# A change to a kernel

A Trainium2 kernel in raw Bass. Each change is traced through the code before it is run; then its result is given, and at the end why.

## The inputs

From the reference program:

~~~python
kernel_name = 'mk_seq_preln_d2_jaxref_r8_461a20'
~~~

The reference program's inputs, by name, type and shape:

~~~text
L0_attn_resid_pre: float32 [2, 1024, 256]
L0_attn_Wq: float32 [2048, 256]
L0_attn_Wk: float32 [2048, 256]
L0_attn_Wv: float32 [2048, 256]
L0_attn_Wo: float32 [256, 2048]
L0_ffn_w_gate_up: float32 [2048, 256]
L0_ffn_w_proj: float32 [256, 1024]
L1_attn_in_proj_weight: float32 [1024, 256]
L1_attn_conv1d_weight: float32 [512, 4]
L1_attn_x_proj_weight: float32 [160, 512]
L1_attn_dt_proj_weight: float32 [512, 128]
L1_attn_dt_proj_bias: float32 [512]
L1_attn_A_log: float32 [512, 16]
L1_attn_D: float32 [512]
L1_attn_out_proj_weight: float32 [256, 512]
L1_ffn_w_gate: float32 [256, 1024]
L1_ffn_w_up: float32 [256, 1024]
L1_ffn_w_down: float32 [1024, 256]
~~~

## The kernel

This version passes the check below. Parts that the changes do not touch are left out, as marked.

~~~python
import math
from contextlib import ExitStack
import numpy as np
import concourse.bass as bass
from concourse import mybir
F32 = mybir.dt.float32
F32R = mybir.dt.float32r
BF16 = mybir.dt.bfloat16
ACT = mybir.ActivationFunctionType
ALU = mybir.AluOpType
AX_X = mybir.AxisListType.X
P = 128
BANK = 512
B, S, D = 2, 1024, 256
KD = D // P
TILES = S // P
H, DH = 16, 128
PAIRS = H // 2
LAST_PAIR = B * PAIRS - 1
F = 4 * D
KF = F // P
GROUP = 64
DI, DN, DR, DC = 512, 16, 128, 4
DT = DI // P
RING = 4
# ... lines 26 to 34 left out
def program(nc, x_in, slopes_in, wqk_in, wv_in, wo_in, wgu0_in, wp0_in, win_in, wx_in, wdt_in,
            wout_in, vec_in, alog_in, wgu1_in, wdn1_in, out):
    ctx = ExitStack()
    with ctx:
        def sem(name):
            return ctx.enter_context(nc.semaphore(name))
        def dram(name, shape, dt):
            return nc.dram_tensor(name, shape, dt).ap()
        def place(stack, name, shape, dt=F32):
            return stack.enter_context(nc.sbuf_tensor(name, shape, dt))
        x = place(ctx, "x", [P, B * TILES, D])
        ident = place(ctx, "ident", [P, P])
# ... lines 47 to 57 left out
        skip_d = vecs[:, DT * (DC + 1):DT * (DC + 2)]
        ps = ctx.enter_context(nc.psum_tensor("ps", [P, 8, BANK], F32))
        bc_dram = dram("bc_dram", (B * 2 * DN, S), F32)
        NQ = KD * 2 * F + KF * D
        NGU = KD * 2 * F
        Q_COLS = (NGU // PAIRS, (NQ - NGU) // PAIRS)
        Q_MAX = max(Q_COLS)
        LOW_BLOCKS, HIGH_BLOCKS = 10, 26
        PLACES = 3
        mem = ExitStack()
# ... lines 68 to 110 left out
        def causal_row(k):
            u, qt = k // 8, k % 8
            at = qt * (qt + 1) // 2 + (HIGH_BLOCKS * u if qt >= 4 else 0)
# ... lines 114 to 119 left out
        sel_mem.close()
        late = ExitStack()
        diag_mem = ExitStack()
        m_dB1 = place(diag_mem, "m_dB1", [P, DN, P])
        diag_mem.close()
        win_hi = place(late, "win_hi", [P, KD, 2 * DI], F32R)
        win_lo = place(late, "win_lo", [P, KD, 2 * DI], F32R)
        wx_hi = place(late, "wx_hi", [P, DT, DR + 2 * DN], F32R)
# ... lines 128 to 135 stand in the diff
        m_xh1 = place(late, "m_xh1", [P, KD, S], F32R)
        m_xl1 = place(late, "m_xl1", [P, KD, S], F32R)
        raw_rest = place(late, "raw_rest", [P, NQ - 2 * KD * S])
        mem = ExitStack()
        gu_hi = place(mem, "gu_hi", [P, KD, 2 * F], F32R)
        gu_lo = place(mem, "gu_lo", [P, KD, 2 * F], F32R)
        dn_hi = place(mem, "dn_hi", [P, KF, D], F32R)
        dn_lo = place(mem, "dn_lo", [P, KF, D], F32R)
        f_mem = ExitStack()
        f_xn = place(f_mem, "f_xn", [P, 2, D])
        f_xh = place(f_mem, "f_xh", [P, 2, D], F32R)
# ... lines 147 to 159 left out
        g_xh = place(mem, "g_xh", [P, 2, KD, BANK], F32R)
        g_xl = place(mem, "g_xl", [P, 2, KD, BANK], F32R)
# ... lines 162 to 166 left out
        mem.close()
        mem = ExitStack()
        m_delta = place(mem, "m_delta", [P, DT, S])
        uy_mem = ExitStack()
        m_u = place(uy_mem, "m_u", [P, DT, S])
        m_y = place(uy_mem, "m_y", [P, DT, S])
        uy_mem.close()
        xc_hi = place(mem, "xc_hi", [P, DT, S], F32R)
        xc_lo = place(mem, "xc_lo", [P, DT, S], F32R)
        m_xc = place(mem, "m_xc", [P, DT, S])
# ... lines 177 to 187 stand in the diff
        m_xl0 = place(pre, "m_xl0", [P, KD, S], F32R)
        low_mem = ExitStack()
        m_xp = place(low_mem, "m_xp", [P, 2, DC - 1 + S])
        m_dl_h = place(low_mem, "m_dl_h", [P, S], F32R)
        m_dl_l = place(low_mem, "m_dl_l", [P, S], F32R)
        m_bc = place(low_mem, "m_bc", [2 * DN, S])
        low_mem.close()
        m_l = place(pre, "m_l", [P, DT, S])
        pre.close()
# ... lines 197 to 203 stand in the diff
        m_e = m_uT[:, :, :, :].rearrange("p h t c -> p (h t c)").rearrange("p (e n) -> p e n", n=S)
        m_xn1 = m_uT[:, 0, :, :]
        m_x = ((m_xh0, m_xl0), (m_xh1, m_xl1))
        m_dB = (raw_rest[:, :].rearrange("p (n q) -> p n q", q=P), m_dB1)
        m_zT = m_z[:, :, :].rearrange("p a n -> p (a n)").rearrange("p (h t c) -> p h t c", h=2, c=2 * P)
        m_yT = m_xc[:, :, :].rearrange("p a n -> p (a n)").rearrange("p (h t c) -> p h t c", h=2, c=2 * P)
        m_da = m_y
        m_uB = m_u[:, :, :].rearrange("p a n -> p (a n)").rearrange("p (r t c) -> p r t c", r=2, c=2 * P)
        m_xn = m_u[:, 0:2, :].rearrange("p a n -> p (a n)").rearrange("p (t d) -> p t d", d=D)
        ends = {e: sem(f"{e}_phases") for e in ("sp", "pe", "act", "dve", "pool")}
        seen = sem("seen")
        x_first, x_in_s, const_in = sem("x_first"), (sem("x_in0"), sem("x_in1")), sem("const_in")
# ... lines 216 to 236 left out
        (g_stat, g_mv, g_eps, g_rstd, g_xn_s, g_xt, g_xh_s, g_xl_s, g_gu, g_silu, g_hd, g_absd, g_step, g_sp, g_hh_s,
         g_hl_s, g_dn, g_res) = (
            sem(n) for n in (
                "g_stat", "g_mv", "g_eps", "g_rstd", "g_xn_ready", "g_xt_full", "g_xh_ready", "g_xl_ready",
                "g_gu_full", "g_silu", "g_h_done", "g_abs_done", "g_step", "g_sparse", "g_hh_ready", "g_hl_ready",
                "g_dn_full", "g_res"))
# ... lines 243 to 255 stand in the diff
        def phase_end(eng, me, number):
            eng.drain().then_inc(ends[me], 1)
            for other in ends:
                if other != me:
                    eng.wait_ge(ends[other], number)
        def passes(exact_weights=False):
            return ((0, 0), (1, 0)) if exact_weights else ((0, 0), (0, 1), (1, 0))
        def s_bank(n):
            return 2 * (n % 2)
        def unit(b, half, it, v, e):
            return it * (2 * RING) + ((2 * b + half) * HALF_UNITS + 2 * v + e)
        def pair(b, half, it, v):
            return it * RING + ((2 * b + half) * (HALF_UNITS // 2) + v)
        def y_block(t, e):
            return ps[:, t // 2, (t % 2) * 2 * P + e * P:(t % 2) * 2 * P + (e + 1) * P]
        def y_bank(b, e):
            if e < 2:
                return 4 + 2 * e
            return (6, 4)[e - 2] if b < B - 1 else (2, 0)[e - 2]
# ... lines 275 to 303 left out
        def _(sp):
# ... lines 305 to 360 left out
            at = 0
# ... lines 362 to 400 left out
        def pe_free(pe, p, pos, begin=False, last=False):
# ... lines 402 to 418 left out
        def pe_qk(pe, p, b, m, pos):
            pe.wait_ge(w_lo_s, p + 1)
            u, kind = m // 2, m % 2
            for c in range(2):
                bank = ps[:, s_bank(pos) + c, :]
                seq = [(a, w, k) for a, w in passes() for k in range(KD)]
# ... lines 425 to 429 left out
        def pe_qk_half(pe, m, c):
            u, kind = m // 2, m % 2
            seq = [(a, w, k) for a, w in passes() for k in range(KD)]
# ... lines 433 to 437 left out
        def pe_v(pe, p, b, m, bank):
            pe.wait_ge(wv_lo_s, p + 1)
            for t in range(4):
                tok = (4 * m + t) * P
                cols = ps[:, bank + t // 2, (t % 2) * 2 * DH:(t % 2 + 1) * 2 * DH]
                seq = [(a, w, k) for a, w in passes() for k in range(KD)]
# ... lines 444 to 474 left out
        def pe_transposes(pe, p, idx):
# ... lines 476 to 479 left out
            for r in range(r0, 4):
                at = causal_row(8 * u + 4 * g + r)[0] + j * P
# ... lines 482 to 498 left out
        def pe_out(pe, p, m, pos):
            pe.wait_ge(wo_lo_s, p + 1)
            pe.wait_ge(z_read, p * 4 + (3 + m + 2))
            for t in range(4):
                tok = (4 * m + t) * P
                cols = ps[:, s_bank(pos) + t // 2, (t % 2) * D:(t % 2 + 1) * D]
                seq = [(a, w, u) for u in range(2) for a, w in passes()]
# ... lines 506 to 606 left out
        def pe_ffn(pe, n_bodies):
# ... lines 608 to 614 left out
            def gate_up(p, j):
                pe.wait_ge(f_xt_lo, p + 1)
                for c in range(2):
                    s = 2 * j + c
                    pe.wait_ge(f_hd, p * 4 + (s + 1))
                    for half in range(2):
                        seq = [(a, w, k) for a, w in passes(True) for k in range(KD)]
# ... lines 622 to 636 left out
            def down(p, j):
                pe.wait_ge(f_ht_lo, p * 4 + (2 * j + 2 + 2))
                pe.wait_ge(f_res, p * 2 + (j + 2))
                seq = [(a, w, k) for a, w in passes(True) for k in range(KF)]
# ... lines 641 to 690 left out
        def pe_sparse(pe):
            def gate_up(u, e, part=0):
# ... lines 693 to 698 left out
                at = (2 * e + u % 2) * P
                for half in range(2):
                    seq = [(a, w, k) for a, w in passes() for k in range(KD)]
# ... lines 702 to 707 left out
            def down(u, t):
# ... lines 709 to 711 left out
                seq = [(e, a, w) for e in range(4) for a, w in passes()]
# ... lines 713 to 742 left out
        def pe_in_proj(pe, b, e, c, bank):
            hi, lo = m_x[b]
            seq = [(a, w, k) for a, w in passes() for k in range(KD)]
# ... lines 746 to 750 left out
        def pe_in_z(pe, b, t, bank):
            hi, lo = m_x[b]
            seq = [(a, w, k) for a, w in passes() for k in range(KD)]
# ... lines 754 to 765 left out
        def pe_mamba_pre(pe, b):
# ... lines 767 to 778 left out
            if b:
                pe.wait_ge(m_o_added, TILES // 2 * b)
# ... lines 781 to 811 left out
            for half in range(2):
# ... lines 813 to 817 left out
                for e in range(2):
                    pe.wait_ge(m_sp, 5 * DT * b + 3 * DT + 2 * (2 * half + e) + 2)
                    for t in range(TILES):
                        mm = nc.tensor.transpose(ps[:, 4 * half + t // 2, (t % 2) * 2 * P + e * P:
                                                    (t % 2) * 2 * P + (e + 1) * P],
# ... lines 823 to 832 stand in the diff
                                             m_uB[:, v % 2, t, e * P:(e + 1) * P], ident[:, :])
                t = TILES - 1
                nc.tensor.matmul(ps[:, 4 + 2 * e + t // 4, (t % 4) * P:(t % 4 + 1) * P],
                                 m_uT[:, half, t, e * P:(e + 1) * P], m_dB[b][:, bass.ds(it * RING + v, 1), :],
                                 start=True, stop=True).then_inc(db_done, 1)
            def add_state(half, it, v, e, end=False):
                pe.wait_ge(hc_done, unit(b, half, it, v, e) + 1)
                for t in range(TILES):
                    mm = nc.tensor.matmul(y_block(t, e), m_h[:, 2 * (v % 2) + e, t * P:(t + 1) * P], ident[:, :],
# ... lines 842 to 853 stand in the diff
            for e in range(2):
                pe.wait_ge(ut1_read, 2 * b + e + 1)
                expand(0, 0, 0, e)
            begin_y(0)
            for v in range(1, RING):
                pe.wait_ge(diag_b, DIAG_POOL * b + v + 1)
                for e in range(2):
                    expand(0, 0, v, e)
                    add_state(0, 0, v - 1, e)
            pe.wait_ge(diag_b, DIAG_POOL * (b + 1))
            pe.wait_ge(diag_b_rest, (DN - DIAG_POOL) * (b + 1))
            with pe.Fori(1, last + 1) as it:
                for v in range(RING):
                    for e in range(2):
                        expand(0, it, v, e)
                        if v:
                            add_state(0, it, v - 1, e)
                        else:
                            add_state(0, it - 1, RING - 1, e)
            for e in range(2):
                expand(1, 0, 0, e)
                add_state(0, last, RING - 1, e, end=True)
# ... lines 876 to 900 stand in the diff
                        expand(1, it, v, e)
                        if v:
                            add_state(1, it, v - 1, e)
                        else:
                            add_state(1, it - 1, RING - 1, e)
            for e in range(2):
# ... lines 907 to 929 stand in the diff
        def _(pe):
            pe.wait_ge(pool_const, 4)
            pe_attention(pe)
# ... lines 933 to 943 left out
            pe.wait_ge(scan_done, 4 + 2 * HALF_UNITS)
            pe_in_x(pe, 1, range(2))
            pe.wait_ge(yz_done, 3)
            pe_mamba_out(pe, 0, (0, 1), range(4))
            pe.wait_ge(yz_done, 4)
            pe_y_turn(pe, 0, 2)
# ... lines 950 to 959 stand in the diff
            pe_mamba_scan(pe, 1)
# ... lines 961 to 967 stand in the diff
            pe_sparse(pe)
        def act_norm(act, n, hi, bank0=0, halves=range(2)):
            for half in halves:
                for k in range(KD):
                    act.wait_ge(n_tp, 4 * n + 2 * half + k + 1)
                    nc.scalar.activation(hi[:, k, half * BANK:(half + 1) * BANK], ps[:, bank0 + 2 * half + k, :],
                                         ACT.Copy).then_inc(n_hi, 1)
        def act_attention(act):
            flat4, flat3 = "p a b c -> p (a b c)", "p a b -> p (a b)"
            def split_qk(p):
                act.wait_ge(w_in, p * 16 + 16)
                nc.scalar.activation(wqk_hi[:, :, :, :].rearrange(flat4), wqk_raw[:, :, :, :].rearrange(flat4),
                                     ACT.Copy).then_inc(w_hi_s, 1)
            def split_v(p):
                act.wait_ge(wv_in_s, p * 16 + 16)
                nc.scalar.activation(wv_hi[:, :, :].rearrange(flat3), wv_raw[:, :, :].rearrange(flat3),
                                     ACT.Copy).then_inc(w_hi_s, 1)
            def split_out(p):
                act.wait_ge(wo_in_s, p * 16 + 16)
                act.wait_ge(o_full, p * 2)
                nc.scalar.activation(wo_hi[:, :, :].rearrange(flat3), wo_raw[:, :, :].rearrange(flat3),
                                     ACT.Copy).then_inc(wo_hi_s, 1)
# ... lines 990 to 999 left out
            def v(p, m, pos):
                act.wait_ge(v_full, p * 2 + (m + 1))
                act.wait_ge(pv_done, p * 24 + (PLACES if m else PLACES - 4))
                nc.scalar.activation(v_hi[:, 4 * m:4 * m + 4, :].rearrange("p t n -> p (t n)"),
                                     ps[:, s_bank(pos):s_bank(pos) + 2, :].rearrange("p a n -> p (a n)"),
                                     ACT.Copy).then_inc(v_split, 1)
# ... lines 1006 to 1009 left out
            def copy(p, k, count, bank):
                at, n = causal_row(k)
# ... lines 1012 to 1014 left out
                nc.scalar.activation(prob[:, at:at + n], flat[:, o:o + n], ACT.Copy).then_inc(s_copied, 1)
            def exps(p, k, order=MASK_ROWS):
                at, n = causal_row(k)
# ... lines 1018 to 1020 left out
            def pts(p, idx):
# ... lines 1022 to 1024 left out
                nc.scalar.activation(turned(pt_hi, edge_hi, idx, r0), ps[:, 4 + idx % 2, r0 * P:BANK],
                                     ACT.Copy).then_inc(pt_split, 1)
            def z(p, u, g):
                act.wait_ge(pv_done, p * 24 + (HALF * u + (12 if g else 4) + PLACES))
                nc.scalar.activation(z_hi[:, u, g * BANK:(g + 1) * BANK], ps[:, 6 + g, :],
                                     ACT.Copy).then_inc(z_split, 1)
# ... lines 1031 to 1172 left out
        def act_ffn_weights(act, chunks):
            for i in chunks:
                whole, hi, _ = weight_chunks()[i]
                nc.scalar.activation(hi, whole, ACT.Copy).then_inc(fw_hi, 1)
# ... lines 1177 to 1231 left out
        def act_sparse_rows_hi(act, q):
            for k in range(KD):
                act.wait_ge(g_xt, 2 * q + k + 1)
                nc.scalar.activation(g_xh[:, q % 2, k, :], turned_rows(q, k), ACT.Copy).then_inc(g_xh_s, 1)
        def act_sparse(act):
# ... lines 1237 to 1250 left out
            def h_hi(u, c):
                toks = slice(c * BANK // 2, (c + 1) * BANK // 2)
                act.wait_ge(g_sp, 2 * u + c + 1)
                nc.scalar.activation(g_hh[:, u % 2, :, toks], g_h[:, u % 2, :, toks], ACT.Copy).then_inc(g_hh_s, 1)
# ... lines 1255 to 1281 left out
            for t in range(2, QUAD):
                act.wait_ge(g_sp, 2 * final + t)
                nc.scalar.activation(g_hh[:, final % 2, :, t * P:(t + 1) * P], g_h[:, final % 2, :, t * P:(t + 1) * P],
                                     ACT.Copy).then_inc(g_hh_s, 1)
        def mamba_weights():
# ... lines 1287 to 1293 stand in the diff
            return parts
        def act_mamba_weights(act):
# ... lines 1296 to 1301 stand in the diff
            if e >= 2:
                act.wait_ge(m_conv, DT * b + e - 1)
            for c in range(2):
                act.wait_ge(m_in_full, 16 * b + 2 * e + c + 1)
                bank = ps[:, in_bank(b, 2 * e + c), :]
                nc.scalar.activation(m_xp[:, e % 2, DC - 1 + c * BANK:DC - 1 + (c + 1) * BANK], bank,
                                     ACT.Copy).then_inc(m_in_read, 1)
                nc.scalar.activation(m_delta[:, e, c * BANK:(c + 1) * BANK], bank, ACT.Copy,
                                     scale=conv_w[:, e * DC + DC - 1:e * DC + DC]).then_inc(m_in_read, 1)
        def act_mamba_pre(act, b):
            for e in range(DT):
                act.wait_ge(m_conv, DT * b + e + 1)
                nc.scalar.activation(m_xc[:, e, :], m_delta[:, e, :], ACT.Silu).then_inc(m_silu, 1)
                act.wait_ge(m_silu, DT * b + e + 1)
                nc.scalar.activation(xc_hi[:, e, :], m_xc[:, e, :], ACT.Copy).then_inc(m_xc_hi, 1)
# ... lines 1317 to 1321 left out
            for c in range(2):
                act.wait_ge(m_xd_full, 4 * b + c + 1)
                nc.scalar.activation(m_dl_h[:, c * BANK:(c + 1) * BANK], ps[:, 2 * c, :],
                                     ACT.Copy).then_inc(m_xd_read, 1)
            for c in range(2):
                act.wait_ge(m_xd_full, 4 * b + 2 + c + 1)
                nc.scalar.activation(m_bc[:, c * BANK:(c + 1) * BANK], ps[0:2 * DN, 2 * c + 1, :],
                                     ACT.Copy).then_inc(m_xd_read, 1)
# ... lines 1330 to 1348 left out
            nc.scalar.activation(m_bT[:, :, :].rearrange("p t n -> p (t n)"), ps[:, 4, 0:2 * DN * TILES],
                                 ACT.Copy).then_inc(bt_read, 1)
            act.wait_ge(ut_full, 2 * b + 1)
            for c in range(2):
                nc.scalar.activation(m_uT[:, 0, 4 * c:4 * c + 4, :].rearrange("p t c -> p (t c)"),
                                     ps[:, 2 * c:2 * c + 2, :].rearrange("p a n -> p (a n)"),
                                     ACT.Copy).then_inc(ut0_read, 1)
# ... lines 1356 to 1358 left out
        def act_mamba_scan(act, b):
            last = DN // RING - 1
            def spread(half, it, v):
                act.wait_ge(db_done, unit(b, half, it, v, 0) + 2)
                for t in range(TILES - 1):
                    nc.scalar.activation(m_uB[:, v % 2, t, :], m_uT[:, half, t, :], ACT.Copy,
                                         scale=m_bT[:, t, bass.ds(it * RING + v, 1)]).then_inc(ub_done, 1)
            def decays(half, it, v):
                for e in range(2):
                    act.wait_ge(scan_done, unit(b, half, it, v, e) + 1)
                    nc.scalar.activation(m_da[:, 2 * (v % 2) + e, :], m_delta[:, 2 * half + e, :], ACT.Exp,
                                         scale=negA[:, bass.ds(it * (RING * DT) + (DT * v + 2 * half + e), 1)]
                                         ).then_inc(da_done, 1)
            def four(half, it, y0=False):
# ... lines 1373 to 1379 stand in the diff
            act.wait_ge(bt_read, b + 1)
            spread(0, 0, 0)
            act.wait_ge(ut_full, 2 * b + 2)
# ... lines 1383 to 1390 left out
            four(1, 1, y0=True)
            spread(1, 2, 0)
            with act.Fori(2, last) as it:
# ... lines 1394 to 1404 stand in the diff
        def act_quant(act):
            for n in range(0, 12, 2):
                act.wait_ge(q_tp, n + 1)
                nc.scalar.activation(quant_bank(n), ps[:, n % 4, :].bitcast(BF16)[:, 0:BANK],
                                     ACT.Copy).then_inc(q_ev_act, 1)
        @block.scalar
        def _(act):
# ... lines 1412 to 1419 left out
            act_in_x(act, 0, 0)
            act_in_x(act, 0, 1)
# ... lines 1422 to 1438 stand in the diff
            act_sparse(act)
        def dve_norm_stats(dve, n, b, tiles=range(TILES)):
            for t in tiles:
                nc.vector.bn_stats(stats[:, t, :], x[:, b * TILES + t, :]).then_inc(n_stat, 1)
            for t in tiles:
                dve.wait_ge(n_stat, TILES * n + t + 1)
                nc.vector.bn_aggr(mv[:, t, :], stats[:, t, :]).then_inc(n_mv, 1)
        def dve_norm_xn(dve, n, b, xn):
            dve.wait_ge(n_rstd, n + 1)
            for t in range(TILES):
                nc.vector.tensor_scalar(xn[:, t, :], x[:, b * TILES + t, :], mv[:, t, 0:1], rstd[:, t:t + 1],
                                        ALU.subtract, ALU.mult).then_inc(n_xn, 1)
        def dve_norm_lo(dve, n, lo, hi, bank0=0, halves=range(2)):
            for half in halves:
                for k in range(KD):
                    dve.wait_ge(n_hi, 4 * n + 2 * half + k + 1)
                    cols = slice(half * BANK, (half + 1) * BANK)
                    nc.vector.tensor_tensor(lo[:, k, cols], ps[:, bank0 + 2 * half + k, :],
                                            hi[:, k, cols].bitcast(F32), ALU.subtract).then_inc(n_lo, 1)
        def dve_attention(dve):
            def head_bias(p, b, u):
                dve.wait_ge(masked, p * 16 + (8 * u + 8 - 16))
                nc.vector.tensor_scalar(bias[:, u, :], ramp[:, :], slopes[:, bass.ds((p - PAIRS * b) * 2 + u, 1)],
                                        None, ALU.mult).then_inc(bias_ready, 1)
            def qk(p, m, pos):
                dve.wait_ge(hi_done, p * 4 + (m + 1))
                src = ps[:, s_bank(pos):s_bank(pos) + 2, :].rearrange("p a n -> p (a n)")
                if m % 2 == 0:
                    nc.vector.scalar_tensor_tensor(qk_lo[:, m, :], src, SCALE, qk_hi[:, m, :].bitcast(F32),
                                                   ALU.mult, ALU.subtract).then_inc(s_read, 1)
                else:
                    nc.vector.tensor_tensor(qk_lo[:, m, :], src, qk_hi[:, m, :].bitcast(F32),
                                            ALU.subtract).then_inc(s_read, 1)
# ... lines 1472 to 1481 left out
            def first_bias(u):
                nc.vector.tensor_scalar(bias[:, u, :], ramp[:, :], slopes[:, u:u + 1], None,
                                        ALU.mult).then_inc(bias_ready, 1)
            def first_xn(t):
                nc.vector.tensor_scalar(a_xn[:, t, :], x[:, t, :], mv[:, t, 0:1], rstd[:, t:t + 1],
                                        ALU.subtract, ALU.mult).then_inc(n_xn, 1)
            def mask(p, k, order=LOAD_ROWS):
                at, n = causal_row(k)
# ... lines 1490 to 1496 left out
            def pt_rest(p, idx):
                r0 = value_block(idx)[3]
                dve.wait_ge(pt_split, p * 24 + (idx + 1))
                nc.vector.tensor_tensor(turned(pt_lo, edge_lo, idx, r0), ps[:, 4 + idx % 2, r0 * P:BANK],
                                        turned(pt_hi, edge_hi, idx, r0).bitcast(F32),
                                        ALU.subtract).then_inc(pt_read, 1)
# ... lines 1503 to 1544 left out
            def q_parts(p, b):
# ... lines 1546 to 1580 left out
                def result():
                    after()
                    at = (p - PAIRS * b) * n + NGU * b
# ... lines 1584 to 1868 left out
        def dve_sparse(dve):
# ... lines 1870 to 1973 left out
            for t in range(2, QUAD):
                toks = slice(t * P, (t + 1) * P)
                dve.wait_ge(g_hh_s, 2 * final + t)
                nc.vector.tensor_tensor(g_hl[:, final % 2, :, toks], g_h[:, final % 2, :, toks],
                                        g_hh[:, final % 2, :, toks].bitcast(F32), ALU.subtract).then_inc(g_hl_s, 1)
            for i in range(2):
                residual(UNITS // 2 - 1, i)
        def dve_mamba_weights(dve):
            for n, (whole, hi, lo) in enumerate(mamba_weights()):
                dve.wait_ge(mw_hi, n + 1)
                nc.vector.tensor_tensor(lo, whole, hi.bitcast(F32), ALU.subtract).then_inc(mw_lo, 1)
# ... lines 1985 to 1988 left out
        def dve_mamba_pre(dve, b):
# ... lines 1990 to 1997 left out
            def xc_low(e):
                dve.wait_ge(m_xc_hi, DT * b + e + 1)
                nc.vector.tensor_tensor(xc_lo[:, e, :], m_xc[:, e, :], xc_hi[:, e, :].bitcast(F32),
                                        ALU.subtract).then_inc(m_xc_lo, 1)
# ... lines 2002 to 2017 left out
            for c in range(2):
                dve.wait_ge(m_xd_read, 4 * b + c + 1)
                cols = slice(c * BANK, (c + 1) * BANK)
                nc.vector.tensor_tensor(m_dl_l[:, cols], ps[:, 2 * c, :], m_dl_h[:, cols].bitcast(F32),
                                        ALU.subtract).then_inc(m_xd_lo, 1)
            dve.wait_ge(m_xd_full, 4 * (b + 1))
            k = 0
            def did(ins):
                nonlocal k
                ins.then_inc(m_sp, 1)
                k += 1
                dve.wait_ge(m_sp, 5 * DT * b + k)
            for e in range(DT):
                dve.wait_ge(m_dt_act, 4 * DT * b + 3 * e + 3)
                did(nc.vector.tensor_scalar(m_u[:, e, :], m_e[:, e, :], 1.0, -1.0, ALU.add, ALU.add))
                did(nc.vector.tensor_tensor(m_y[:, e, :], m_e[:, e, :], m_u[:, e, :], ALU.subtract))
# ... lines 2034 to 2044 left out
            for n in range(DIAG_POOL, DN):
                nc.vector.tensor_scalar(m_dB[b][:, n, :], ident[:, :], m_bT[:, TILES - 1, n:n + 1], None,
                                        ALU.mult).then_inc(diag_b_rest, 1)
        def dve_mamba_scan(dve, b):
            def state(half, it, v, es=range(2)):
                for e in es:
                    n = unit(b, half, it, v, e)
                    dve.wait_ge(da_done, n + 1)
                    dve.wait_ge(y_added, n + 5)
                    dve.wait_ge(db_done, n + 5)
                    nc.vector.tensor_tensor_scan(m_h[:, 2 * (v % 2) + e, :], m_da[:, 2 * (v % 2) + e, :], drive(e),
                                                 0.0, ALU.mult, ALU.add).then_inc(scan_done, 1)
            with dve.Fori(0, DN // RING) as it:
                for v in range(RING):
                    state(0, it, v)
            for v in range(RING):
                state(1, 0, v)
                if v == 0:
                    for c in range(2):
# ... lines 2064 to 2072 stand in the diff
                    dve_sparse_stats(dve, 0)
            with dve.Fori(3, DN // RING) as it:
                for v in range(RING):
                    state(1, it, v)
        def dve_mamba_gate(dve, b, half, c):
            dve.wait_ge(y_added, 8 + (2 * b + half + 1) * HALF_UNITS)
# ... lines 2079 to 2089 stand in the diff
                dve.wait_ge(fw_hi, i + 1)
                nc.vector.tensor_tensor(lo, whole, hi.bitcast(F32), ALU.subtract).then_inc(fw_lo, 1)
        def dve_mamba_post(dve, b):
            if b < B - 1:
                dve.wait_ge(hc_done, 2 * HALF_UNITS * (b + 1))
                dve_pad(dve)
            if b == B - 1:
                dve_mamba_end(dve)
# ... lines 2098 to 2114 stand in the diff
            for n in range(1, 12, 2):
                dve.wait_ge(q_tp, n + 1)
                nc.vector.tensor_copy(quant_bank(n), ps[:, n % 4, :].bitcast(BF16)[:, 0:BANK]).then_inc(q_ev_dve, 1)
        @block.vector
        def _(dve):
# ... lines 2120 to 2122 left out
            dve.sem_inc(scan_done, 4)
# ... lines 2124 to 2141 left out
        def pool_attention(pool):
            def clip(p, k, order=LOAD_ROWS):
                at, n = causal_row(k)
# ... lines 2145 to 2148 left out
            def norm(p, k):
                at, n = causal_row(k)
                pool.wait_ge(recip_done, row_count(p, k, EXP_ROWS))
                pool.sem_inc(seen, 1)
                nc.gpsimd.tensor_scalar(prob[:, at:at + n], prob[:, at:at + n], rinv[:, k:k + 1], 1.0,
                                        ALU.mult, ALU.mult).then_inc(norm_done, 1)
# ... lines 2155 to 2193 left out
            def first_rows(tiles, eps, ready, count):
# ... lines 2195 to 2197 left out
                nc.gpsimd.tensor_tensor(rstd[:, tiles], rstd[:, tiles], half_neg[:, tiles], ALU.pow).then_inc(ready, 1)
# ... lines 2199 to 2219 left out
        def pool_ffn(pool, n_bodies):
# ... lines 2221 to 2231 left out
            def body(p, last, rows=False):
                if not last:
                    norm(p + 1)
                for j in range(2):
# ... lines 2236 to 2240 left out
                    nc.gpsimd.tensor_scalar(f_inv[:, j:j + 1], f_ssq[:, j:j + 1], 1.0 / F, RMS_EPS,
                                            ALU.mult, ALU.add).then_inc(f_ssp, 1)
# ... lines 2243 to 2258 left out
        def pool_mamba_scan(pool, b):
            pool.wait_ge(bt_read, b + 1)
            pool.wait_ge(m_bc_out, 16 * (b + 1))
# ... lines 2262 to 2270 stand in the diff
                        pool.wait_ge(c_in[v], it * 16 + ((2 * b + half) * (DN // RING) * 16 + 16))
                        for e in range(2):
                            pool.wait_ge(scan_done, unit(b, half, it, v, e) + 5)
                            state = m_h[:, 2 * (v % 2) + e, :]
                            nc.gpsimd.tensor_tensor(state, state, m_C[:, v, :], ALU.mult).then_inc(hc_done, 1)
        @block.gpsimd
        def _(pool):
            nc.gpsimd.memset(ident[:, :], 0.0).then_inc(pool_const, 1)
            nc.gpsimd.memset(ident_bf[:, :], 0.0).then_inc(pool_const, 1)
            pool.wait_ge(pool_const, 2)
            for m in (ident, ident_bf):
# ... lines 2282 to 2285 left out
            pool.sem_inc(y_added, 8)
            pool.sem_inc(f_ssp, 2)
            pool.sem_inc(db_done, 4)
# ... lines 2289 to 2291 left out
            nc.gpsimd.affine_select(out=ramp[:, :], in_=ramp[:, :], compare_op=ALU.is_ge, fill=MASKED,
                                    base=S - P, pattern=[[-1, S]], channel_multiplier=1).then_inc(pool_const, 1)
            pool_attention(pool)
            phase_end(pool, "pool", PH_A)
            pool_ffn(pool, B * TILES // 2)
            pool_norm(pool, B + 1)
            for b in range(B):
                pool_mamba_scan(pool, b)
            pool_sparse(pool)
def _alibi_slopes(n):
    start = 2 ** (-2 ** (-(math.log2(n) - 3)))
    return [start * start ** i for i in range(n)]
# ... lines 2304 to 2344 left out
~~~

## The check

Each version is built for the chip and then run in the instruction-level simulator with its race detector on. The run must end, and the outputs must be finite and agree with the reference within bounds. A version can fail by a data race, a semaphore race, a deadlock, NaN or inf, wrong values, a read of memory that it has not written, or a refusal by the build. The simulator fills memory that was never written with NaN and refuses most reads of bytes that still belong to an earlier tile.

## Change 1, to the kernel above

~~~diff
--- before.py
+++ after.py
@@ -128,8 +128,7 @@
         wx_lo = place(late, "wx_lo", [P, DT, DR + 2 * DN], F32R)
         wdt_hi = place(late, "wdt_hi", [P, DI], F32R)
         wdt_lo = place(late, "wdt_lo", [P, DI], F32R)
-        wout_hi = place(late, "wout_hi", [P, DT, D], F32R)
-        wout_lo = place(late, "wout_lo", [P, DT, D], F32R)
+        wout = place(late, "wout", [P, DT, D])
         raw_mem = ExitStack()
         raw = place(raw_mem, "raw", [P, NQ])
         raw_mem.close()
@@ -171,17 +170,17 @@
         m_u = place(uy_mem, "m_u", [P, DT, S])
         m_y = place(uy_mem, "m_y", [P, DT, S])
         uy_mem.close()
+        xd_mem = ExitStack()
+        m_xD = place(xd_mem, "m_xD", [P, DT, S])
+        xd_mem.close()
         xc_hi = place(mem, "xc_hi", [P, DT, S], F32R)
         xc_lo = place(mem, "xc_lo", [P, DT, S], F32R)
         m_xc = place(mem, "m_xc", [P, DT, S])
         z_mem = ExitStack()
         m_z = place(z_mem, "m_z", [P, DT, S])
         z_mem.close()
-        m_yh = place(mem, "m_yh", [P, DT, S], F32R)
-        t_mem = ExitStack()
-        m_uT = place(t_mem, "m_uT", [P, 2, TILES, 2 * P])
-        t_mem.close()
-        m_yl = place(mem, "m_yl", [P, DT, S], F32R)
+        m_yc = place(mem, "m_yc", [P, DT, S])
+        m_uT = place(mem, "m_uT", [P, 2, TILES, 2 * P])
         m_bT = place(mem, "m_bT", [P, TILES, 2 * DN])
         pre = ExitStack()
         m_xh0 = place(pre, "m_xh0", [P, KD, S], F32R)
@@ -197,7 +196,6 @@
         scan_mem = ExitStack()
         m_h = place(scan_mem, "m_h", [P, 4, S])
         m_C = place(scan_mem, "m_C", [P, RING, S])
-        m_dD = place(scan_mem, "m_dD", [P, DT, P])
         scan_mem.close()
         mem.close()
         late.close()
@@ -242,14 +240,14 @@
                 "g_dn_full", "g_res"))
         (mw_in, mw_hi, mw_lo, m_pad, m_in_full, m_in_read, m_z_read, m_tap, m_conv, m_silu, m_xc_hi, m_xc_lo, m_xd_full,
          m_xd_read, m_xd_lo, m_bc_out, m_dt_full, m_dt_act, m_sp, m_pre, bt_full, bt_read, ut_full, ut0_read, ut1_read,
-         c_in0, c_in1, c_in2, c_in3, da_done, ub_done, diag_b, diag_b_rest, diag_d,
-         db_done, scan_done, hc_done, y_added, yt_full, yz_done, y_hi, y_lo, m_o_full, m_o_added) = (
+         c_in0, c_in1, c_in2, c_in3, da_done, ub_done, diag_b, diag_b_rest, xd_done,
+         db_done, scan_done, hc_done, y_added, yz_done, y0_turned, y0_copied, y1_turned, y1_copied, m_o_full, m_o_added) = (
             sem(n) for n in (
                 "mw_in", "mw_hi", "mw_lo", "m_pad", "m_in_full", "m_in_read", "m_z_read", "m_tap", "m_conv", "m_silu",
                 "m_xc_hi", "m_xc_lo", "m_xd_full", "m_xd_read", "m_xd_lo", "m_bc_out", "m_dt_full", "m_dt_act",
                 "m_softplus", "m_pre", "bt_full", "bt_read", "ut_full", "ut0_read", "ut1_read",
-                "c_in0", "c_in1", "c_in2", "c_in3", "da_done", "ub_done", "diag_b", "diag_b_rest", "diag_d", "db_done",
-                "scan_done", "hc_done", "y_added", "yt_full", "yz_done", "y_hi", "y_lo", "m_o_full",
+                "c_in0", "c_in1", "c_in2", "c_in3", "da_done", "ub_done", "diag_b", "diag_b_rest", "xd_done", "db_done",
+                "scan_done", "hc_done", "y_added", "yz_done", "y0_turned", "y0_copied", "y1_turned", "y1_copied", "m_o_full",
                 "m_o_added"))
         c_in = (c_in0, c_in1, c_in2, c_in3)
         block = ctx.enter_context(nc.Block())
@@ -823,10 +821,12 @@
                                                  m_u[:, 2 * half + e, t * P:(t + 1) * P], ident[:, :])
                 mm.then_inc(ut_full, 1)
         def pe_mamba_scan(pe, b):
-            def expand(half, it, v, e):
+            def expand(half, it, v, e, after_y=False):
                 n = unit(b, half, it, v, e)
                 pe.wait_ge(scan_done, n + 3)
                 for t in range(TILES - 1):
+                    if after_y and t % 4 == 0:
+                        pe.wait_ge(y0_copied, 4 * b + 2 * e + t // 4 + 1)
                     if e == 0:
                         pe.wait_ge(ub_done, pair(b, half, it, v) * (TILES - 1) + (t + 1))
                     mm = nc.tensor.transpose(ps[:, 4 + 2 * e + t // 4, (t % 4) * P:(t % 4 + 1) * P],
@@ -842,12 +842,12 @@
                                           start=False, stop=end and e == 1 and t % 2 == 1, is_transpose=True,
                                           skip_group_check=True)
                 mm.then_inc(y_added, 1)
-            def begin_y(half):
-                for e in range(2):
-                    pe.wait_ge(diag_d, DT * b + 2 * half + e + 1)
+            def begin_y(half, es=range(2)):
+                for e in es:
+                    pe.wait_ge(xd_done, DT * b + 2 * half + e + 1)
                     for t in range(TILES):
-                        nc.tensor.matmul(y_block(t, e), m_xc[:, 2 * half + e, t * P:(t + 1) * P],
-                                         m_dD[:, 2 * half + e, :], start=e == 0 and t % 2 == 0, stop=False,
+                        nc.tensor.matmul(y_block(t, e), m_xD[:, 2 * half + e, t * P:(t + 1) * P], ident[:, :],
+                                         start=e == 0 and t % 2 == 0, stop=False, is_transpose=True,
                                          skip_group_check=True)
             last = DN // RING - 1
             pe.wait_ge(diag_b, DIAG_POOL * b + 1)
@@ -876,25 +876,30 @@
             for e in range(2):
                 expand(1, 0, 1, e)
             pe.wait_ge(yz_done, 4 * b + 2)
-            begin_y(1)
             for e in range(2):
+                begin_y(1, (e,))
                 add_state(1, 0, 0, e)
-            for v in range(2, RING):
+                expand(1, 0, 2, e)
+            for e in range(2):
+                add_state(1, 0, 1, e)
+            for e in range(2):
+                expand(1, 0, 3, e)
+                add_state(1, 0, 2, e)
+            for v in range(2):
                 for e in range(2):
-                    expand(1, 0, v, e)
-                    add_state(1, 0, v - 1, e)
-            for v in range(RING):
-                if v == 2:
-                    for e in range(2):
-                        pe.wait_ge(scan_done, unit(b, 1, 1, v, e) + 3)
-                        pe_y_turn(pe, b, e)
-                        add_state(1, 1, v - 1, e)
-                for e in range(2):
-                    if v == 2:
-                        pe.wait_ge(y_lo, DT * b + e + 1)
                     expand(1, 1, v, e)
-                    if v != 2:
-                        add_state(1, 1 if v else 0, (v - 1) % RING, e)
+                    add_state(1, v, (v - 1) % RING, e)
+            pe.wait_ge(scan_done, unit(b, 1, 1, 2, 0) + 3)
+            pe_y_turn(pe, b, 0)
+            expand(1, 1, 2, 0, after_y=True)
+            pe.wait_ge(scan_done, unit(b, 1, 1, 2, 1) + 3)
+            pe_y_turn(pe, b, 1)
+            add_state(1, 1, 1, 0)
+            expand(1, 1, 2, 1, after_y=True)
+            add_state(1, 1, 1, 1)
+            for e in range(2):
+                expand(1, 1, 3, e)
+                add_state(1, 1, 2, e)
             with pe.Fori(2, last + 1) as it:
                 for v in range(RING):
                     for e in range(2):
@@ -907,23 +912,27 @@
                 add_state(1, last, RING - 1, e, end=True)
                 if b == B - 1:
                     pe.wait_ge(scan_done, 4 + 2 * B * HALF_UNITS)
-                    pe_mamba_out(pe, b, (0, 1), range(4 * e, 4 * e + 4))
+                    pe_mamba_out(pe, b, (0, 1), (range(2), range(2, 5))[e])
         def pe_y_turn(pe, b, e):
             at = y_bank(b, e)
             for t in range(TILES):
                 mm = nc.tensor.transpose(ps[:, at + t // 4, (t % 4) * P:(t % 4 + 1) * P],
                                          m_yT[:, e // 2, t, (e % 2) * P:(e % 2 + 1) * P], ident[:, :])
-            mm.then_inc(yt_full, 1)
+                if e < 2 and t % 4 == 3:
+                    mm.then_inc(y0_turned, 1)
+            if e >= 2:
+                mm.then_inc(y1_turned, 1)
         def pe_mamba_out(pe, b, ks, tiles=range(TILES)):
             for k in ks:
-                pe.wait_ge(y_lo, DT * b + k + 1)
+                if k < 2:
+                    pe.wait_ge(y0_copied, 4 * b + 2 * k + 2)
+                else:
+                    pe.wait_ge(y1_copied, 2 * b + k - 1)
             for t in tiles:
-                seq = [(a, w, k) for k in ks for a, w in passes()]
-                for i, (a, w, k) in enumerate(seq):
+                for k in ks:
                     mm = nc.tensor.matmul(ps[:, 4 * b + t // 2, (t % 2) * D:(t % 2 + 1) * D],
-                                          (m_yh, m_yl)[a][:, k, t * P:(t + 1) * P], (wout_hi, wout_lo)[w][:, k, :],
-                                          start=(k == 0 and i == 0 and t % 2 == 0),
-                                          stop=(k == DT - 1 and i == len(seq) - 1 and t % 2 == 1))
+                                          m_yc[:, k, t * P:(t + 1) * P], wout[:, k, :],
+                                          start=(k == 0 and t % 2 == 0), stop=(k == DT - 1 and t % 2 == 1))
                 if ks[-1] == DT - 1:
                     mm.then_inc(m_o_full, 1)
         @block.tensor
@@ -950,10 +959,10 @@
             pe.wait_ge(m_in_read, 16 + 4)
             pe_y_turn(pe, 0, 3)
             pe_mamba_out(pe, 0, (0, 1), range(4, TILES))
-            pe.wait_ge(y_lo, 3)
+            pe.wait_ge(y1_copied, 1)
             pe_in_x(pe, 1, range(2, 4))
             pe_mamba_out(pe, 0, (2,))
-            pe.wait_ge(y_lo, 4)
+            pe.wait_ge(y1_copied, 2)
             pe_in_x(pe, 1, range(4, 8))
             pe_mamba_out(pe, 0, (3,))
             pe_mamba_pre(pe, 1)
@@ -961,7 +970,8 @@
             pe.wait_ge(yz_done, 8)
             pe_y_turn(pe, 1, 2)
             pe_y_turn(pe, 1, 3)
-            pe.wait_ge(y_lo, 8)
+            pe_mamba_out(pe, 1, (0, 1), range(5, TILES))
+            pe.wait_ge(y1_copied, 4)
             pe_sparse_turn(pe, 0)
             pe_mamba_out(pe, 1, (2,))
             pe_mamba_out(pe, 1, (3,))
@@ -1287,7 +1297,7 @@
             flat3 = "p k n -> p (k n)"
             parts, at = [], 0
             for hi, lo, cols in ((win_hi, win_lo, KD * 2 * DI), (wx_hi, wx_lo, DT * (DR + 2 * DN)),
-                                 (wdt_hi, wdt_lo, DI), (wout_hi, wout_lo, DT * D)):
+                                 (wdt_hi, wdt_lo, DI)):
                 flat = (lambda t: t[:, :]) if hi is wdt_hi else (lambda t: t[:, :, :].rearrange(flat3))
                 parts.append((raw[:, at:at + cols], flat(hi), flat(lo)))
                 at += cols
@@ -1296,6 +1306,9 @@
             act.wait_ge(mw_in, 64)
             for whole, hi, _ in mamba_weights():
                 nc.scalar.activation(hi, whole, ACT.Copy).then_inc(mw_hi, 1)
+            at = KD * 2 * DI + DT * (DR + 2 * DN) + DI
+            nc.scalar.activation(wout[:, :, :].rearrange("p k n -> p (k n)"), raw[:, at:at + DT * D],
+                                 ACT.Copy).then_inc(mw_hi, 1)
         def act_in_x(act, b, e):
             if e == 0:
                 act.wait_ge(m_pad, b + 1)
@@ -1373,7 +1386,7 @@
                 for v in range(RING):
                     decays(half, it, v)
                     if y0 and v == 2:
-                        act_y_hi(act, b, (0, 1))
+                        act_y0(act, b)
                     if v < RING - 1:
                         spread(half, it, v + 1)
             act.wait_ge(ut0_read, 2 * (b + 1))
@@ -1394,11 +1407,17 @@
                 four(1, it)
                 spread(1, it + 1, 0)
             four(1, last)
-        def act_y_hi(act, b, tiles):
+        def act_y0(act, b):
+            for e in range(2):
+                for c in range(2):
+                    act.wait_ge(y0_turned, 4 * b + 2 * e + c + 1)
+                    nc.scalar.activation(m_yc[:, e, c * BANK:(c + 1) * BANK], ps[:, y_bank(b, e) + c, :],
+                                         ACT.Copy).then_inc(y0_copied, 1)
+        def act_y1(act, b, tiles):
             for e in tiles:
-                act.wait_ge(yt_full, DT * b + e + 1)
-                nc.scalar.activation(m_yh[:, e, :], ps[:, y_bank(b, e):y_bank(b, e) + 2, :]
-                                     .rearrange("p a n -> p (a n)"), ACT.Copy).then_inc(y_hi, 1)
+                act.wait_ge(y1_turned, 2 * b + e - 1)
+                nc.scalar.activation(m_yc[:, e, :], ps[:, y_bank(b, e):y_bank(b, e) + 2, :]
+                                     .rearrange("p a n -> p (a n)"), ACT.Copy).then_inc(y1_copied, 1)
         def quant_bank(n):
             gu, dn = (t[:, :, :].rearrange("p k n -> p (k n)") for t in (gu_hi, dn_hi))
             return gu[:, n * BANK:(n + 1) * BANK] if n < 8 else dn[:, (n - 8) * BANK:(n - 7) * BANK]
@@ -1422,17 +1441,15 @@
             act_mamba_pre(act, 0)
             act_mamba_scan(act, 0)
             act_in_x(act, 1, 0)
-            act_y_hi(act, 0, (2, 3))
+            act_y1(act, 0, (2, 3))
             act_in_x(act, 1, 1)
             act_mamba_pre(act, 1)
             act_mamba_scan(act, 1)
             act.wait_ge(fw_in, 80)
             act.wait_ge(da_done, 2 * B * HALF_UNITS)
             act_ffn_weights(act, (0, 1))
-            act_y_hi(act, 1, (2,))
-            act_ffn_weights(act, (2,))
-            act_y_hi(act, 1, (3,))
-            act_ffn_weights(act, (3,))
+            act_y1(act, 1, (2, 3))
+            act_ffn_weights(act, (2, 3))
             act_sparse_rows_hi(act, 0)
             act.wait_ge(scan_done, 4 + 2 * B * HALF_UNITS)
             act_ffn_weights(act, (4, 5))
@@ -2021,6 +2038,9 @@
                 nc.vector.tensor_tensor(m_dl_l[:, cols], ps[:, 2 * c, :], m_dl_h[:, cols].bitcast(F32),
                                         ALU.subtract).then_inc(m_xd_lo, 1)
             dve.wait_ge(m_xd_full, 4 * (b + 1))
+            for e in range(DT):
+                nc.vector.tensor_scalar(m_xD[:, e, :], m_xc[:, e, :], skip_d[:, e:e + 1], None,
+                                        ALU.mult).then_inc(xd_done, 1)
             k = 0
             def did(ins):
                 nonlocal k
@@ -2064,9 +2084,6 @@
                         dve_mamba_gate(dve, b, 0, c)
             for v in range(RING):
                 state(1, 1, v)
-                if v == 1:
-                    dve_mamba_y_lo(dve, b, 0)
-                    dve_mamba_y_lo(dve, b, 1)
             for v in range(RING):
                 state(1, 2, v)
                 if v == 3 and b == B - 1:
@@ -2079,11 +2096,6 @@
             nc.vector.tensor_tensor(m_yT[:, half, 4 * c:4 * c + 4, :],
                                     ps[:, 2 * c:2 * c + 2, :].rearrange("p a (t n) -> p (a t) n", t=2),
                                     m_zT[:, half, 4 * c:4 * c + 4, :], ALU.mult).then_inc(yz_done, 1)
-        def dve_mamba_y_lo(dve, b, e):
-            dve.wait_ge(y_hi, DT * b + e + 1)
-            nc.vector.tensor_tensor(m_yl[:, e, :],
-                                    ps[:, y_bank(b, e):y_bank(b, e) + 2, :].rearrange("p a n -> p (a n)"),
-                                    m_yh[:, e, :].bitcast(F32), ALU.subtract).then_inc(y_lo, 1)
         def dve_ffn_weights(dve, chunks):
             for i in chunks:
                 whole, hi, lo = weight_chunks()[i]
@@ -2098,17 +2110,12 @@
                 return
             for c in range(2):
                 dve_mamba_gate(dve, b, 1, c)
-            for e in range(2, DT):
-                dve_mamba_y_lo(dve, b, e)
         def dve_mamba_end(dve):
             b = B - 1
             for c in range(2):
                 dve_mamba_gate(dve, b, 1, c)
             dve_ffn_weights(dve, [0])
             dve_sparse_norm(dve, 0)
-            for e in range(2, DT):
-                dve_mamba_y_lo(dve, b, e)
-            dve.wait_ge(y_lo, B * DT)
             dve_sparse_rows_lo(dve, 0)
             dve_ffn_weights(dve, [1, 2, 3])
         def dve_quant(dve):
@@ -2262,9 +2269,6 @@
             for n in range(DIAG_POOL):
                 nc.gpsimd.tensor_scalar(m_dB[b][:, n, :], ident[:, :], m_bT[:, TILES - 1, n:n + 1], None,
                                         ALU.mult).then_inc(diag_b, 1)
-            for e in range(DT):
-                nc.gpsimd.tensor_scalar(m_dD[:, e, :], ident[:, :], skip_d[:, e:e + 1], None,
-                                        ALU.mult).then_inc(diag_d, 1)
             for half in range(2):
                 with pool.Fori(0, DN // RING) as it:
                     for v in range(RING):
~~~

### Trace

1. Hunks in order.
- Placement: `wout_hi`/`wout_lo` become one F32 `wout`.
- Placement: `m_xD` [P, 4, 1024] enters through `xd_mem`, right after `uy_mem.close()`. `m_yh`/`m_yl` become `m_yc`, and `m_uT` gets its own bytes.
- `m_dD` leaves `scan_mem`.
- Semaphores: `diag_d`, `yt_full`, `y_hi`, `y_lo` go. `xd_done`, `y0_turned`, `y0_copied`, `y1_turned`, `y1_copied` arrive.
- PE scan: `expand` gains `after_y`; `begin_y` transposes `m_xD` against `ident`; the start of half 1 is reordered.
- PE output: `pe_y_turn` increments new counters, `pe_mamba_out` does one fp32 product, and the tile split is 2/3/3.
- ACT: `wout` copy, `act_y0`, `act_y1`.
- DVE: writes `m_xD` in `dve_mamba_pre`; the `y_lo` work goes.
- Pool: the `m_dD` loop goes.

2. The `wout` change. The loop in `mamba_weights` now gives three parts, so ACT makes 3 + 1 = 4 increments of `mw_hi`, as before. The source offset is `KD * 2 * DI + DT * (DR + 2 * DN) + DI`, where the fourth part used to begin. DVE's `mw_lo` reaches 3 instead of 4. Any wait on `mw_lo` would be in left-out lines, so that count cannot be settled here.

3. Which bytes does `m_xD` own? The order is `m_delta`, then `m_u` and `m_y` in `uy_mem`, `uy_mem.close()`, then `m_xD` in `xd_mem`, `xd_mem.close()`, then `xc_hi`, `xc_lo`. Each is 4 × 1024 × 4 = 16 KiB per partition. The listing uses closing a stack to lay later tensors over earlier ones. With `uy_mem` already closed, `m_xD` starts just after `m_delta`, which is where `m_u` starts. So `m_xD`, `m_u` and `xc_hi` occupy the same 16 KiB. Sharing with `xc_hi` may be harmless; sharing with `m_u` depends on lifetimes.

4. Lifetime against `xc_hi`: DVE first does `dve.wait_ge(m_xd_full, 4 * (b + 1))`, so the projection that `m_xd_full` counts is complete. Then `m_xD[:, e, :] = m_xc[:, e, :] * skip_d` is written for e = 0..3, with `xd_done` reaching 4 for b = 0. That overlay is consistent with the printed wait.

5. Lifetime against `m_u`. Directly after those four instructions, the same DVE function runs `did(nc.vector.tensor_scalar(m_u[:, e, :], m_e[:, e, :], 1.0, -1.0, ...))` for each e. With e = 0 this writes bytes 0 to 4095 of the region, exactly `m_xD[:, 0, :]`. The only wait ahead of it is on `m_dt_act`; nothing waits for `xd_done` on DVE, and nothing waits for PE to have read `m_xD`. By e = 3 every skip product has been replaced by softplus temporaries. PE reads `m_xD` only in `begin_y`, in the scan, long after.

6. Worse, `m_u` keeps being written in the scan: `m_uB = m_u[...]("p (r t c)", r=2, c=2 * P)`. Slot r = 0 covers elements 0..2047, which is `m_xD[:, 0:2, :]`; slot r = 1 covers `m_xD[:, 2:4, :]`. ACT's `spread` writes `m_uB[:, v % 2, t, :]` for t = 0..6.

7. Is PE's read of `m_xD` ordered against those ACT writes? For b = 0, PE issues `expand(0, 0, 0, e)` for both e, then `begin_y(0)`, whose only wait is `pe.wait_ge(xd_done, e + 1)`. It reads `m_xD[:, 0, :]` and `m_xD[:, 1, :]`, that is, slot r = 0.
ACT's `spread(0, 0, 2)` writes slot 0 again. Its wait is `db_done >= unit(0, 0, 0, 2, 0) + 2` = 4 + 2 = 6. Pool starts `db_done` at 4, and the two expands at v = 0 bring it to 6. Those expands are ahead of `begin_y(0)` on PE, so the condition holds without `begin_y(0)` having run. Before it, ACT needs `decays(0, 0, 1)`, with `scan_done` >= unit + 1 = 3 and 4, met by the initial 4. Nothing else makes ACT wait for `begin_y(0)`. PE's read and ACT's write of the same bytes are thus unordered: a data race on every schedule.

8. A middle case gives the same. `begin_y(1, (0,))` reads `m_xD[:, 2, :]`, inside slot 1, with only `xd_done` and `yz_done` waits, while ACT's spreads keep refilling slot 1 for odd v. `spread(1, 0, 3)` waits on `db_done` = unit(1, 0, 3, 0) + 2, which counts the two expands at v = 1. Those are before `begin_y(1)` in PE order. That is again unordered.

9. Values, were the race ignored: `begin_y(0)` would put spread u·B, or leftover u at t = 7, into y where D·x belongs. That is finite and wrong.

10. The reordered PE start of half 1. Are the accumulating groups intact? Only e = 0 with even t has `start`, opening each of banks 0..3; e = 1 then enters with its bits clear. `add_state(1, 0, 0, 0)` lies on e = 0 columns. That stays valid. The Trainium skill says an fp32 transpose sets the bits, and `add_state` accumulates the same way.

11. Does the y turn deadlock? PE waits `scan_done >= unit(1, 1, 2, 0) + 3`, which with the offset of 4 needs scans through (1, 1, 1, 0). Its expand is issued, its decays precede `act_y0`, and the add it needs, (1, 0, 3, 0), is issued at v = 0. `act_y0` waits `y0_turned` 1 and 2 from turn 0, then 3 and 4 from turn 1. PE's `expand(1, 1, 2, 0, after_y=True)` waits `y0_copied` 1 and 2, and its spread was issued before `act_y0`. No cycle appears.

12. Counters across batches: `y0_copied` gains 4 and `y1_copied` gains 2 per batch. `pe_mamba_out` waits 4b + 2k + 2 and 2b + k − 1, so 2, 4 and 1, 2 for b = 0, then 6, 8 and 3, 4 for b = 1. The trace finds them consistent. The 2/3/3 split covers tiles 0..7 once; tile 4 goes to bank 6 after all scans.

13. Weighing: steps 5 to 8 stand on the printed placement and waits. The race on the shared `m_u`/`m_xD` bytes exists on every schedule and is met at the first batch's scan, before any output comparison could show the wrong values of step 9. The unseen `mw_lo` wait is only a possibility. The forecast is that the race detector reports unordered accesses to the overlaid bytes.

Verdict before the run: it fails with a data race (chance of passing: 5 in 100).

### Result

The version failed with a data race.

~~~text
RaceCondition: Single-core race (core 0)
WRITE(m_u) without proper synchronization with prior op WRITE(m_xD) which is DVE instruction #1885, but this WRITE is only synchronized with DVE instructions through #1884.
Prior Instruction I-12583 : DVE TensorScalarPtr wait:S[m_xd_full]>=4 out=[dt.float32@m_xD_set:[[4096, 128], [1, 1024]]] in=[dt.float32@m_xc_set:[[4096, 128], [1, 1024]], dt.float32@vecs_set+20:[[24, 128], [1, 1]]] op0=AluOpType.mult reverse0=False op1=AluOpType.bypass reverse1=False apply_transpose=False is_tensor_scalar_addr=False is_scalar_tensor_tensor=False is_tensor_tensor_scan=False negate_second_output=False  update:S[xd_done]++1
Current Instruction I-12588 : DVE TensorScalarPtr wait:S[m_dt_act]>=3 out=[dt.float32@m_u_set:[[4096, 128], [1, 1024]]] in=[dt.float32@m_uT_set:[[4096, 128], [1, 1024]], 1, -1] op0=AluOpType.add reverse0=False op1=AluOpType.add reverse1=False apply_transpose=False is_tensor_scalar_addr=False is_scalar_tensor_tensor=False is_tensor_tensor_scan=False negate_second_output=False  update:S[m_softplus]++1
~~~

## Trying a fix

Step 5 found it: the first softplus write to `m_u` (I-12588, waiting only for `m_dt_act`) overwrites `m_xD` from I-12583, DVE #1885. Steps 6 to 8 hold too, so a wait cannot suffice. The products need bytes kept through `begin_y(1)`; `m_xc` supplies them after its last read.

~~~diff
--- before.py
+++ after.py
@@ -171,7 +171,4 @@
         m_y = place(uy_mem, "m_y", [P, DT, S])
         uy_mem.close()
-        xd_mem = ExitStack()
-        m_xD = place(xd_mem, "m_xD", [P, DT, S])
-        xd_mem.close()
         xc_hi = place(mem, "xc_hi", [P, DT, S], F32R)
         xc_lo = place(mem, "xc_lo", [P, DT, S], F32R)
@@ -207,4 +204,5 @@
         m_yT = m_xc[:, :, :].rearrange("p a n -> p (a n)").rearrange("p (h t c) -> p h t c", h=2, c=2 * P)
         m_da = m_y
+        m_xD = m_xc
         m_uB = m_u[:, :, :].rearrange("p a n -> p (a n)").rearrange("p (r t c) -> p r t c", r=2, c=2 * P)
         m_xn = m_u[:, 0:2, :].rearrange("p a n -> p (a n)").rearrange("p (t d) -> p t d", d=D)
@@ -2039,7 +2037,4 @@
                                         ALU.subtract).then_inc(m_xd_lo, 1)
             dve.wait_ge(m_xd_full, 4 * (b + 1))
-            for e in range(DT):
-                nc.vector.tensor_scalar(m_xD[:, e, :], m_xc[:, e, :], skip_d[:, e:e + 1], None,
-                                        ALU.mult).then_inc(xd_done, 1)
             k = 0
             def did(ins):
@@ -2063,4 +2058,7 @@
                                       ).then_inc(ut1_read, 1)
             dve.wait_ge(bt_read, b + 1)
+            for e in range(DT):
+                nc.vector.tensor_scalar(m_xD[:, e, :], m_xc[:, e, :], skip_d[:, e:e + 1], None,
+                                        ALU.mult).then_inc(xd_done, 1)
             for n in range(DIAG_POOL, DN):
                 nc.vector.tensor_scalar(m_dB[b][:, n, :], ident[:, :], m_bT[:, TILES - 1, n:n + 1], None,
~~~

The scaled values now take the bytes that `begin_y` read before the change, and each gate writes `m_yT` there only after its half's adds. `xd_done` keeps its counts and no space is added. The in-place product must follow the last plain read of `m_xc`, likely among the left-out `did` operations. The removed `y_lo` waits near the sparse phase, or a left-out `mw_lo` wait, may hide a second fault. Passing is somewhat more likely than not. Chance of passing: 64 in 100.

The patched version passed the check.

The passing run confirms, in the simulator and not on a chip, that `m_xD` in the bytes of `m_xc` clears the reported race. The patch cures the fault and keeps the new `begin_y`; the skip products are only issued later, after the softplus work. That `m_xc` has no later plain reader was a guess at left-out lines, which the run bears out. Neither the alias nor the moved loop was tested alone.

## Why change 1 failed

The deciding rule comes from the message: two DVE writes to the same bytes need a synchronisation, even though one engine makes both. Before the change, the skip term came from `m_dD` and `m_xc`, which the `m_u` write does not touch.

A chip would be harmed. Before `begin_y(0)`, PE has transposed `m_u` after `m_sp` waits, so `m_xD` has already been overwritten in the code's own order.

The trace in hindsight. Steps 3 and 5 decided it: shared bytes, and no DVE wait on `xd_done` before the `m_u` write.

Step 13 is false in "met at the first batch's scan": the reported pair is two DVE writes in `dve_mamba_pre`, before the scan.

Step 7 places the race between PE's read and ACT's spread. Its numbers recount (6 for `db_done`, 3 and 4 for `scan_done`), but its "Nothing else makes ACT wait" rests partly on ACT scan lines left out. No run shows that race or step 8's. The patched version has neither, since PE now reads the skip products from the bytes of `m_xc`; step 9's wrong values go with it.

The passing run settles in the simulator the `mw_lo` doubt of step 2. It also bears out steps 10 to 12, whose accumulation, turn order and counters the patch leaves as the change had them.

To carry over. When a change places a new tensor after a stack has been closed, list every tensor whose bytes overlap it and check that each value's last read is ordered before the next writer. Look also for a wait that orders two writes of the same bytes, even when one engine makes both.
